# A change to a kernel

A Trainium2 kernel in Tile for eight cores. Each change is traced through the code before it is run; then its result is given, and at the end why.

## The inputs

From the reference program:

~~~python
kernel_name = 'mk_conv_preact_d1_conv_nchw256_336103'
~~~

The reference program's inputs, by name, type and shape, before any split over the cores:

~~~text
x: bfloat16 [32, 256, 56, 56]
L0_conv_qk_w: bfloat16 [512, 256]
L0_conv_v_w: bfloat16 [256, 256]
~~~

## The kernel

This version passes the check below.

~~~python
import concourse.bass as bass
from concourse import mybir
from concourse.libnrt import PhysicalAddress, get_dma_mask_from_physical
from concourse.masks import make_identity
from concourse.replica_groups import logical_to_physical_core_id
BF = mybir.dt.bfloat16
F32 = mybir.dt.float32
AF = mybir.ActivationFunctionType
OP = mybir.AluOpType
POOL = mybir.EngineType.Pool
NIMG = 4
HW = 3136
SLOTS = 3
EPS = 1e-5
SCALE = 64 ** (-0.5)
def input_shard_spec():
    return {}
class Main:
    def __init__(self, tc, ins, outs):
        self.tc, self.nc = tc, tc.nc
        self.x, self.wqk, self.wv = ins["x"], ins["L0_conv_qk_w"], ins["L0_conv_v_w"]
        self.out = outs[0]
    def pools(self, es):
        tc = self.tc
        e = es.enter_context
        self.cst = e(tc.sbuf_pool(name="cst", bufs=1))
        self.xp = e(tc.sbuf_pool(name="xp", bufs=2))
        self.xt_p = e(tc.sbuf_pool(name="xt_p", bufs=3))
        self.up = e(tc.sbuf_pool(name="up", bufs=2))
        self.vp = e(tc.sbuf_pool(name="vp", bufs=2))
        self.np_ = e(tc.sbuf_pool(name="natp", bufs=6))
        self.pp = e(tc.sbuf_pool(name="pp", bufs=8))
        self.sp = e(tc.sbuf_pool(name="sp", bufs=2))
        self.ps = e(tc.psum_pool(name="ps", bufs=1))
        self.turn = 0
    def consts(self):
        nc, cst = self.nc, self.cst
        self.ident = cst.tile([128, 128], BF, name="ident")
        make_identity(nc, self.ident[:])
        self.G = cst.tile([128, 128], F32, name="G")
        nc.vector.memset(self.G[:], 0.125)
        g3 = self.G[:].rearrange("p (g e) -> p g e", e=8)
        nc.gpsimd.affine_select(
            out=g3, in_=g3, compare_op=OP.is_ge, fill=0.0, base=0,
            pattern=[[-8, 16], [0, 8]], channel_multiplier=1,
        )
        nc.gpsimd.affine_select(
            out=g3, in_=g3, compare_op=OP.is_ge, fill=0.0, base=7,
            pattern=[[8, 16], [0, 8]], channel_multiplier=-1,
        )
        self.nhalf = cst.tile([128, 2], F32, name="nhalf")
        nc.vector.memset(self.nhalf[:], -0.5)
        self.Z = cst.tile([128, 80], BF, name="Z")
        nc.vector.memset(self.Z[:], 0.0)
        nc.vector.memset(self.Z[:, 15:16], 1.0)
        self.Z0 = cst.tile([128, 64], BF, name="Z0")
        nc.vector.memset(self.Z0[:], 0.0)
        nc.vector.memset(self.Z0[:, 0:1], 1.0)
        nc.vector.memset(self.Z0[:, 16:64], 1.0)
        self.B = cst.tile([128, 16, 64], BF, name="B")
        nc.vector.tensor_tensor(
            out=self.B[:],
            in0=self.ident[:, 0:16].unsqueeze(2).to_broadcast([128, 16, 64]),
            in1=self.ident[:, 64:80].unsqueeze(2).to_broadcast([128, 16, 64]),
            op=OP.add,
        )
    def weights(self):
        nc, cst = self.nc, self.cst
        raw = cst.tile([128, 6, 256], BF, name="wraw")
        nc.scalar.dma_start(out=raw[:, 0:4, :], in_=self.wqk.rearrange("(b p) c -> p b c", p=128))
        nc.scalar.dma_start(out=raw[:, 4:6, :], in_=self.wv.rearrange("(b p) c -> p b c", p=128))
        self.WT = cst.tile([128, 2, 768], BF, name="WT")
        for ct in range(2):
            for b in range(6):
                ps = self.psum("psW", BF)
                nc.tensor.transpose(ps[:, 0:128], raw[:, b, ct * 128:(ct + 1) * 128], self.ident[:])
                nc.scalar.copy(self.WT[:, ct, b * 128:(b + 1) * 128], ps[:, 0:128])
    def psum(self, name, dt=F32):
        self.turn += 1
        return self.ps.tile([128, 512 if dt == F32 else 1024], dt, name=name, tag=f"u{self.turn % 8}")
    def load(self, n):
        nc = self.nc
        xt = self.xt_p.tile([128, 2, HW], BF, name="xt")
        src = self.x[bass.ds(self.pid * NIMG + n, 1)].rearrange("o (t p) h w -> p (o t) (h w)", p=128)
        for ct in range(2):
            nc.sync.dma_start(out=xt[:, ct, :], in_=src[:, ct, :])
        return xt
    def norm_steps(self, xt, img, split=False):
        nc, sp = self.nc, self.sp
        bn = sp.tile([128, 2, 7, 6], F32, name="bn")
        mv = sp.tile([128, 2, 2], F32, name="mv")
        def stat(ct, a):
            nc.vector.bn_stats(bn[:, ct, a, :], xt[:, ct, a * 448:(a + 1) * 448])
        def finish():
            nbn = 1 if split else 2
            for ct in range(nbn):
                nc.vector.bn_aggr(mv[:, ct, :], bn[:, ct].rearrange("p a s -> p (a s)"))
            sq = sp.tile([128, 2, 1], F32, name="sq")
            nc.vector.tensor_tensor(out=sq[:, 0:nbn], in0=mv[:, 0:nbn, 0:1], in1=mv[:, 0:nbn, 0:1], op=OP.mult)
            nc.vector.tensor_tensor(out=mv[:, 0:nbn, 1:2], in0=mv[:, 0:nbn, 1:2], in1=sq[:, 0:nbn], op=OP.add)
            if split:
                nc.vector.tensor_scalar(out=mv[:, 1, :], in0=sums[:], scalar1=1.0 / HW, scalar2=None, op0=OP.mult)
            gp = self.psum("psG")
            nc.tensor.matmul(gp[:, 0:4], self.G[:], mv[:].rearrange("p a s -> p (a s)"), start=True, stop=True)
            gm = sp.tile([128, 2, 2], F32, name="gm")
            nc.vector.tensor_copy(gm[:].rearrange("p a s -> p (a s)"), gp[:, 0:4])
            var = sp.tile([128, 2, 1], F32, name="var")
            nc.vector.tensor_tensor(out=var[:], in0=gm[:, :, 0:1], in1=gm[:, :, 0:1], op=OP.mult)
            nc.vector.scalar_tensor_tensor(
                out=var[:], in0=gm[:, :, 1:2], scalar=EPS, in1=var[:], op0=OP.add, op1=OP.subtract
            )
            rs = sp.tile([128, 2, 1], F32, name="rs")
            nc.gpsimd.tensor_tensor(out=rs[:], in0=var[:], in1=self.nhalf[:].unsqueeze(2), op=OP.pow)
            nb = sp.tile([128, 2, 1], F32, name="nb")
            nc.vector.scalar_tensor_tensor(
                out=nb[:], in0=gm[:, :, 0:1], scalar=-1.0, in1=rs[:], op0=OP.mult, op1=OP.mult
            )
            img["xn"] = self.xp.tile([128, 2, HW], BF, name="xn")
            img["coef"] = rs, nb
        def scale(ct):
            rs, nb = img["coef"]
            nc.vector.tensor_scalar(
                out=img["xn"][:, ct, :], in0=xt[:, ct, :], scalar1=rs[:, ct, :], scalar2=nb[:, ct, :],
                op0=OP.mult, op1=OP.add,
            )
        if split:
            sums = sp.tile([128, 2], F32, name="sums")
            junk = self.xp.tile([128, 2, HW], BF, name="xn")
            nc.scalar.activation(junk[:, 0, :], xt[:, 1, :], AF.Copy, accum_out=sums[:, 0:1])
            nc.scalar.activation(junk[:, 1, :], xt[:, 1, :], AF.Square, accum_out=sums[:, 1:2])
        return [lambda ct=ct, a=a: stat(ct, a) for ct in range(1 if split else 2) for a in range(7)] + [
            finish, lambda: scale(0), lambda: scale(1)
        ]
    def proj_steps(self, u, img, order):
        nc, up = self.nc, self.up
        t = u["t"]
        first = u["n"] == 0 and t == 0
        def wide(nm):
            u[nm] = up.tile([128, HW + 16], BF, name=nm)
            nc.gpsimd.memset(u[nm][:, HW:HW + 16], 0.0)
        def remote(which, a):
            return u[which + "r"][:, 0:HW].rearrange("p (i j a b) -> p a i j b", i=8, j=8, a=7)[:, a]
        def close(which, a, s):
            z5 = u[which + "c"][:, 0:HW].rearrange("p (i j a b) -> p i a j b", i=8, j=8, a=7)
            s4 = s.rearrange("p (r j b) -> p r j b", r=8, j=8)
            return (
                (z5[:, a, a:7], s4[:, 0:7 - a]),
                (z5[:, a + 1, 0:a + 1], s4[:, 7 - a:8]),
            )
        def step(which, a):
            if a == 0 and which != "q":
                wide(which + "r")
                wide(which + "c")
            elif a == 0:
                u["q"] = up.tile([128, HW], BF, name="q")
            ob = {"q": t, "k": 2 + t, "v": 4 + t}[which]
            ps = self.psum("psP")[:, 0:448]
            for ct in range(2):
                nc.tensor.matmul(
                    ps, self.WT[:, ct, ob * 128:(ob + 1) * 128],
                    img["xn"][:, ct, a * 448:(a + 1) * 448], start=(ct == 0), stop=(ct == 1),
                )
            if which == "q":
                nc.scalar.activation(u["q"][:, a * 448:(a + 1) * 448], ps, AF.Copy)
                return
            if first:
                s3 = ps.rearrange("p (i b j) -> p i j b", i=8, b=7)
                if which == "k":
                    nc.vector.tensor_copy(remote("k", a), s3)
                    for d, s in close("k", a, ps):
                        nc.scalar.activation(d, s, AF.Copy)
                else:
                    nc.scalar.activation(remote("v", a), s3, AF.Relu)
                    for d, s in close("v", a, ps):
                        nc.vector.tensor_scalar(out=d, in0=s, scalar1=0.0, scalar2=None, op0=OP.max)
                return
            nat = self.np_.tile([128, 448], BF, name="nat")
            nc.scalar.activation(nat[:], ps, AF.Relu if which == "v" else AF.Copy)
            nc.gpsimd.tensor_copy(remote(which, a), nat[:].rearrange("p (i b j) -> p i j b", i=8, b=7))
            for d, s in close(which, a, nat[:]):
                nc.gpsimd.tensor_copy(d, s)
        return [lambda w=w, p=p: step(w, p) for w, p in order]
    def windows(self, u, kind, w):
        r, j = w
        o = (r * 8 + j) * 49
        x = "rc"[kind]
        k, v = u["k" + x][:, o:o + 64], u["v" + x][:, o:o + 64]
        if kind == 0:
            q = u["q"][:].rearrange("p (a i b j) -> p i j a b", a=7, i=8, b=7)[:, r, j]
        else:
            q = u["q"][:].rearrange("p (i a j b) -> p i j a b", i=8, a=7, j=8)[:, r, j]
        return q, k, v
    def vt_step(self, u, kind, b):
        nc = self.nc
        u["vt", kind, b] = vt = [self.vp.tile([128, 8, 64], BF, name=f"vt{h}") for h in range(2)]
        for h in range(2):
            ps = self.psum("psV", BF)
            for j in range(8):
                for c in range(2):
                    v = self.windows(u, kind, (2 * b + c, j))[2]
                    nc.tensor.transpose(
                        ps[64 * c:64 * c + 64, j * 64:(j + 1) * 64], v[64 * h:64 * h + 64],
                        self.ident[64 * h:64 * h + 64, 64 * h:64 * h + 64],
                    )
            dst = vt[h][:].rearrange("p j d -> p (j d)")
            if h == 0:
                nc.vector.tensor_copy(dst, ps[:, 0:512])
            else:
                nc.scalar.activation(dst, ps[:, 0:512], AF.Copy)
    def s_step(self, u, kind, b):
        nc = self.nc
        S = [self.psum("psS") for _ in range(2)]
        for j in range(8):
            for h in range(2):
                for c in range(2):
                    q, k, _ = self.windows(u, kind, (2 * b + c, j))
                    nc.tensor.matmul(
                        S[h][64 * c:64 * c + 64, j * 49:(j + 1) * 49], k[64 * h:64 * h + 64],
                        q[64 * h:64 * h + 64], start=True, stop=True, skip_group_check=True,
                    )
        u["P", kind, b] = P = [self.pp.tile([128, 392], BF, name=f"P{h}") for h in range(2)]
        for h in range(2):
            nc.scalar.activation(P[h][:], S[h][:, 0:392], AF.Exp, scale=SCALE)
    def den_step(self, u, kind):
        nc = self.nc
        D = [self.psum("psD") for _ in range(2)]
        for b in range(4):
            P = u["P", kind, b]
            for qt in range(4):
                i = qt * 4 + b
                for r in range(2):
                    for h in range(2):
                        first = b == 0 and qt == 0
                        sel = self.Z0[64 * r:64 * r + 49, :] if first else self.Z[64 * r:64 * r + 49, 15 - i:79 - i]
                        nc.tensor.matmul(
                            D[r][64 * h:64 * h + 64, 0:98], sel, P[h][64 * r:64 * r + 49, qt * 98:(qt + 1) * 98],
                            start=first, stop=(b == 3 and qt == 3),
                        )
        u["rec", kind] = rec = [self.sp.tile([128, 98], BF, name=f"rec{r}") for r in range(2)]
        ln = [self.sp.tile([128, 98], F32, name=f"ln{r}") for r in range(2)]
        for r in range(2):
            nc.scalar.activation(ln[r][:], D[r][:, 0:98], AF.Ln)
        for r in range(2):
            nc.scalar.activation(rec[r][:], ln[r][:], AF.Exp, scale=-1.0)
    def rb_step(self, u, kind, b):
        nc = self.nc
        rec, P = u["rec", kind], u["P", kind, b]
        rb = [self.psum("psR") for _ in range(2)]
        for qt in range(4):
            i = qt * 4 + b
            for h in range(2):
                for c in range(2):
                    nc.tensor.matmul(
                        rb[h][64 * c:64 * c + 64, qt * 98:(qt + 1) * 98], self.B[64 * h:64 * h + 64, i, :],
                        rec[c][64 * h:64 * h + 64, :], start=True, stop=True, skip_group_check=True,
                    )
        for h in range(2):
            nc.vector.tensor_tensor(out=P[h][:], in0=P[h][:], in1=rb[h][:, 0:392], op=OP.mult)
    def av_step(self, u, kind, b):
        nc = self.nc
        P, vt = u["P", kind, b], u["vt", kind, b]
        o = [self.psum("psA") for _ in range(2)]
        for j in range(8):
            for c in range(2):
                for h in range(2):
                    oc = o[c][64 * h:64 * h + 64, 0:392]
                    if kind == 0:
                        oc = oc.rearrange("p (a b j) -> p j a b", a=7, b=7)[:, j]
                    else:
                        oc = oc.rearrange("p (a j b) -> p j a b", a=7, j=8)[:, j]
                    nc.tensor.matmul(
                        oc, vt[h][64 * c:64 * c + 49, j, :], P[h][64 * c:64 * c + 49, j * 49:(j + 1) * 49],
                        start=True, stop=True, skip_group_check=True,
                    )
        first = kind == u["kinds"][0]
        dst = u["to"][:]
        src = u["xt"][:, u["t"], :] if first else dst
        for c in range(2):
            r = 2 * b + c
            if kind == 0:
                v = "p (a i w) -> p i a w"
                d, s = (z.rearrange(v, a=7, i=8)[:, r] for z in (dst, src))
                o3 = o[c][:, 0:392].rearrange("p (a w) -> p a w", a=7)
            else:
                d, s = (z[:, 392 * r:392 * r + 392] for z in (dst, src))
                o3 = o[c][:, 0:392]
            nc.vector.tensor_tensor(out=d, in0=o3, in1=s, op=OP.add)
    def send(self, p, u, b):
        nc, tc, cc = self.nc, self.tc, self.cc
        n, t = u["n"], u["t"]
        sl = slice(784 * b, 784 * b + 784)
        slot = p % SLOTS
        land, came, free = self.land[slot], cc.sems[slot], cc.sems[SLOTS + slot]
        for arm in tc.SwitchCoreId([POOL], n=128):
            r = arm.logical % 8
            l0 = arm.logical - r
            phys = [logical_to_physical_core_id(l0 + s) for s in range(8)]
            if r == 0:
                if p == 0:
                    cc.wait_entry_barrier(synchronizes=[z[:] for z in self.land])
                if p >= SLOTS:
                    self.credit(arm, phys, free, land)
                masks = [get_dma_mask_from_physical(phys[s], phys[0]) for s in range(1, 8)]
                cc.wait_inc(came, sum(bin(m).count("1") for m in masks), acquire=[land[:]])
            else:
                if p >= SLOTS:
                    cc.wait_inc(free, 1, block_collective=True)
                pa = PhysicalAddress.from_phys(phys[0])
                cc.remote_dma(
                    land[:, r - 1, :], u["to"][:, sl], remote_sem=came, pid=pa.pnc, routing_id=pa.rid,
                    dma_engine_mask=get_dma_mask_from_physical(phys[r], phys[0]),
                )
        with tc.If(self.pid == 0):
            o = self.out.rearrange("(s n) c h w -> c s n (h w)", n=NIMG)[t * 128:(t + 1) * 128, :, n, sl]
            nc.sync.dma_start(out=o[:, 0], in_=u["to"][:, sl])
            nc.sync.dma_start(out=o[:, 1:8], in_=land[:])
    def credit(self, arm, phys, free, land):
        for s in range(1, 8):
            pa = PhysicalAddress.from_phys(phys[s])
            mask = get_dma_mask_from_physical(phys[0], phys[s])
            self.cc.remote_sem_update(
                free, pid=pa.pnc, routing_id=pa.rid, dma_engine_mask=mask & -mask, release=[land[:]]
            )
    def run(self):
        from contextlib import ExitStack
        nc, tc = self.nc, self.tc
        with ExitStack() as es:
            es.enter_context(nc.allow_low_precision(reason="bf16 reciprocals of fp32 sums"))
            self.pools(es)
            self.pid = nc.sync.partition_id()
            nc.scalar.preload_act_table_set("natural_log_exp_and_others")
            self.consts()
            self.land = [self.cst.tile([128, 7, 784], BF, name=f"land{i}") for i in range(SLOTS)]
            self.cc = es.enter_context(tc.collective(
                replica_groups=[list(range(8))], shared_outs=[z[:] for z in self.land], sems=2 * SLOTS
            ))
            with tc.manual_schedule(engines={
                mybir.EngineType.PE, mybir.EngineType.Activation, mybir.EngineType.DVE, POOL
            }):
                self.body()
    def body(self):
        imgs = [{} for _ in range(NIMG)]
        imgs[0]["xt"] = self.load(0)
        self.weights()
        for s in self.norm_steps(imgs[0]["xt"], imgs[0], True):
            s()
        units = [dict(n=n, t=t, kinds=(0, 1)) for n in range(NIMG) for t in range(2)]
        units[0]["kinds"] = (1, 0)
        by_chunk = [(w, a) for a in range(7) for w in ("k", "q", "v")]
        by_kind = [(w, a) for w in ("k", "q", "v") for a in range(7)]
        todo = self.proj_steps(units[0], imgs[0], by_chunk)
        for s in todo[0:6]:
            s()
        todo = todo[6:]
        batches = [(u, k, b) for u in units for k in u["kinds"] for b in range(4)]
        N = len(batches)
        plan = {}
        for m in range(1, NIMG):
            imgs[m]["xt"] = None
            for i in range(17):
                at = min(i // 3, 7) if m == 1 else 16 * (m - 1) - 8 + min(i, 13) + max(0, i - 14)
                plan.setdefault(at, []).append((m, i))
        steps_of = {}
        def load(m):
            imgs[m]["xt"] = self.load(m)
            steps_of[m] = self.norm_steps(imgs[m]["xt"], imgs[m])
        load(1)
        load(2)
        sends = {}
        for ui, u in enumerate(units):
            for b in range(4):
                at = 8 * ui + 11 + 2 * b if ui < 7 else 8 * ui + 11 + b
                at = max(at, 14 + 2 * b) if ui == 0 else at
                sends.setdefault(at, []).append((u, b))
        pieces = 0
        for g in range(N + 7):
            for v, b in sends.get(g, []):
                self.send(pieces, v, b)
                pieces += 1
            if g < N:
                u, k, b = batches[g]
                it, ui = g % 8, g // 8
                if it == 0:
                    u["xt"] = imgs[u["n"]]["xt"]
                    u["to"] = self.up.tile([128, HW], BF, name="to")
                    if ui > 0 and ui + 1 < len(units):
                        todo = self.proj_steps(units[ui + 1], imgs[units[ui + 1]["n"]], by_kind)
                if ui == 0 and it == 3:
                    todo = self.proj_steps(units[1], imgs[0], by_kind)
                cnt = (3, 6, 6, 4, 4, 4, 4, 5)[it] if ui == 0 else (2, 3, 3, 3, 2, 3, 3, 2)[it]
                steps, todo = todo[0:cnt], todo[cnt:]
                if g == 20:
                    load(3)
            else:
                steps = []
            if ui == 0 and it < 3:
                for s in steps:
                    s()
                steps = []
            if g < N:
                self.s_step(u, k, b)
            if 0 <= g - 5 < N:
                self.rb_step(*batches[g - 5])
            for s in steps[0:1]:
                s()
            if g % 4 == 0 and 0 < g <= N:
                self.den_step(*batches[g - 1][0:2])
            if 0 <= g - 6 < N:
                u6, k6, b6 = batches[g - 6]
                self.av_step(u6, k6, b6)
            for s in steps[1:]:
                s()
            if 0 <= g - 5 < N:
                self.vt_step(*batches[g - 5])
            for m, i in plan.get(g, []):
                steps_of[m][i]()
def kernel(tc, ins, outs):
    Main(tc, ins, outs).run()
~~~

## The check

Each version is built for the chip and then run in the instruction-level simulator with its race detector on. The run must end, and the outputs must be finite and agree with the reference within bounds. A version can fail by a data race, a semaphore race, a deadlock, NaN or inf, wrong values, a read of memory that it has not written, or a refusal by the build. The simulator fills memory that was never written with NaN and refuses most reads of bytes that still belong to an earlier tile. Tile gives a tile its slot at its first write; tiles of one tag take their slots in the order in which the code first writes them, while other ready work may be reordered; a deadlock over slots is found when the kernel is built.

## Change 1, to the kernel above

~~~diff
--- before.py
+++ after.py
@@ -299,12 +299,12 @@
                 if p == 0:
                     cc.wait_entry_barrier(synchronizes=[z[:] for z in self.land])
                 if p >= SLOTS:
-                    self.credit(arm, phys, free, land)
+                    cc.remote_sem_update_broadcast(free, release=[land[:]])
                 masks = [get_dma_mask_from_physical(phys[s], phys[0]) for s in range(1, 8)]
                 cc.wait_inc(came, sum(bin(m).count("1") for m in masks), acquire=[land[:]])
             else:
                 if p >= SLOTS:
-                    cc.wait_inc(free, 1, block_collective=True)
+                    cc.wait_inc(free, 2, block_collective=True)
                 pa = PhysicalAddress.from_phys(phys[0])
                 cc.remote_dma(
                     land[:, r - 1, :], u["to"][:, sl], remote_sem=came, pid=pa.pnc, routing_id=pa.rid,
@@ -314,13 +314,6 @@
             o = self.out.rearrange("(s n) c h w -> c s n (h w)", n=NIMG)[t * 128:(t + 1) * 128, :, n, sl]
             nc.sync.dma_start(out=o[:, 0], in_=u["to"][:, sl])
             nc.sync.dma_start(out=o[:, 1:8], in_=land[:])
-    def credit(self, arm, phys, free, land):
-        for s in range(1, 8):
-            pa = PhysicalAddress.from_phys(phys[s])
-            mask = get_dma_mask_from_physical(phys[0], phys[s])
-            self.cc.remote_sem_update(
-                free, pid=pa.pnc, routing_id=pa.rid, dma_engine_mask=mask & -mask, release=[land[:]]
-            )
     def run(self):
         from contextlib import ExitStack
         nc, tc = self.nc, self.tc
~~~

### Trace

1. The diff, in order.
   - Hunk 1, rank 0 arm of `send`: `self.credit(arm, phys, free, land)` becomes `cc.remote_sem_update_broadcast(free, release=[land[:]])`. It touches semaphore `free = cc.sems[SLOTS + slot]` and buffer `land[slot]`.
   - Hunk 1, other arm: `cc.wait_inc(free, 1, ...)` becomes `cc.wait_inc(free, 2, ...)`.
   - Hunk 2: `credit` is deleted. No tile, tag, bank, shape or data index changes.

2. Calls by hand. There are 8 units with 4 pieces each, so `pieces` runs 0 to 31.
   - p=0, 1, 2 use slots 0, 1, 2 with no credit.
   - p=3 uses slot 0, `free = cc.sems[3]`, and is the first credit.
   - p=16 uses slot 1, `cc.sems[4]`.
   - p=31 uses slot 1 again.
   Both arms test `p >= SLOTS`, so 29 updates on rank 0 meet 29 waits on each of ranks 1 to 7. No piece has one without the other.

3. Does anything still need the deleted function? Its one caller was the replaced line. `phys` is still used for `masks` and `pa`, and `arm` for `r` and `l0`. No dangling name remains.

4. What did the old update deliver? `mask & -mask` keeps the lowest set bit, so one DMA engine posted one increment, matching `wait_inc(free, 1)`. The `came` wait sums set bits of the masks, so the unit throughout is one increment per engine. The new wait therefore needs exactly two per receiver per broadcast.

5. Does the broadcast deliver two? Its body and defaults are not printed, and the Trainium skill does not say. The skill's DMA page gives 16 SDMA engines per NeuronCore, and the replica group is `list(range(8))`. Sixteen engines shared over eight destinations is two each, which agrees with the constant but does not prove it. One each would leave p=3 on ranks 1 to 7 waiting for ever; more than two would let a later wait be met by leftovers. No printed line contradicts two.

6. Can increments for two credits of one slot mix? On slot 0 the first credit is at p=3 and the second at p=6.
   - A peer sends p=3 only after `wait_inc(free, 2)`, which consumes both increments of that credit.
   - Its `remote_dma` then raises `came` on rank 0, which waits for the whole sum before it reads `land`.
   - The p=6 update carries `release=[land[:]]`, so it follows those reads.
   Both increments of p=3 are thus consumed before any of p=6 is sent. The same chain holds between p=28 and p=31 on slot 1. A wait for two from two engines needs no order between the engines, since only the full count passes.

7. Does dropping seven separate releases lose a guard on `land`? The reader is `nc.sync.dma_start(out=o[:, 1:8], in_=land[:])` of piece p-3, traced before piece p's send. The one remaining call releases the same whole region, so the broadcast is held behind the same read. The landing bytes cannot be overwritten early through this path.

8. Could the broadcast's members jam? Only rank 0 executes it inside its `SwitchCoreId` arm, as it alone executed `credit`. Receivers need only their wait, which names the same semaphore. Position is kept too: rank 0 updates before its `came` wait, so a peer's credit for a piece never waits on that same peer's data of that piece. No cycle appears.

9. Does rank 0 receive its own increments? If the broadcast includes the sender, `free` on rank 0 would rise by two each time. The rank 0 arm never waits on `free`, so no local wait could be met by them. Whether the builder objects to an unconsumed count is not shown.

10. Are the transposes a hazard beside remote writes? The skill's hang page warns about crossbar DMA transposes in flight with remote semaphore writes. The transposes here are `nc.tensor.transpose` on the PE, and no DMA call carries a transpose, so that condition is absent.

11. Weighing. Credit and wait pair at every piece, the release covers the same bytes, and successive credits on a slot are chained through `came`. The riskiest new access is the broadcast's increment of `free`, met by `cc.wait_inc(free, 2, block_collective=True)`. Its count is consistent with sixteen engines over eight members but rests on an unprinted helper. If that count fell short, the first failure would be a hang at p=3. The printed lines favour a pass.

Verdict before the run: it passes the check (chance of passing: 64 in 100).

### Result

The version failed with a semaphore race.

~~~text
concourse.bass_interp.WorkerRaceCondition: Worker process crashed during simulation: 1 (exit code 1)
Worker 1 raised bass_rust.SemaphoreRace: SP (I-49364) waits for semaphore $105 collective_4_88 >= 20, which can be met by core 0 (I-3892) (incremented it to 2) and also by Pool (I-35084) (incremented it to 40): on hardware the wait may pass after either.
~~~

## Trying a fix

Step 9 found this self-increment but dismissed it. Core 0's broadcast takes its own free semaphore to 2. Rank 0 announces nothing, so the join pads its arm by 2 per credit. Ten credits give 20 remote plus 20 from Pool, the message's 40; SP's final wait for 20 likely sits on core 0 in worker 1.

~~~diff
--- before.py
+++ after.py
@@ -301,4 +301,5 @@
                 if p >= SLOTS:
                     cc.remote_sem_update_broadcast(free, release=[land[:]])
+                    cc.wait_inc(free, 2, block_collective=True)
                 masks = [get_dma_mask_from_physical(phys[s], phys[0]) for s in range(1, 8)]
                 cc.wait_inc(came, sum(bin(m).count("1") for m in masks), acquire=[land[:]])
~~~

Every arm now announces 2 per credit, so the join has nothing to pad and the total stays at 20 or 18 by slot. The blocking wait puts rank 0's next broadcast after its own two increments. The new risk is a hang if that wait is not fed; it follows the broadcast, which needs only the store of piece p-3, and the message shows that core 0 is reached. Two per receiver remains inferred for the peers. Chance of passing: 85 in 100.

The patched version passed the check.

The pass confirms that rank 0 receives its own two increments and that announcing them closes the race; the patched version was not run on a chip. The broadcast stays. `block_collective=True` adds more order than the fault needs: rank 0's later sends, signals and waits are held until its own increments land. The forecast's "needs only the store of piece p-3" is too narrow: from the second credit on, whatever its slot, the broadcast also follows rank 0's earlier blocking waits.

## Why change 1 failed

The deciding rule is a settled one, not in the message: a switch's join pads each arm up to the largest total that any arm announces on a semaphore, and every announced count is waited for at the end. Padding was harmless before the change because `credit` looped `for s in range(1, 8)`: no remote increment reached rank 0's `free`.

No data depends on that wait.

The trace in hindsight. Step 9 raised the right question and closed it with "The rank 0 arm never waits on `free`, so no local wait could be met by them." It assumed that an arm without a printed wait leaves none. The two arms announce different totals on one `free`, so the join and the end of the kernel supply what the arm does not print.

Step 5 looked for a wrong count of two; the patched version keeps two, so that was not the fault. Step 8's "Only rank 0 executes it" is true of issuing and overlooks receiving. Step 11's "Credit and wait pair at every piece" holds, for the pieces that carry a credit, on ranks 1 to 7 only: the increments that rank 0 receives have no declared count in its arm.

To carry over. When a loop of updates to named peers becomes a broadcast, check whether the sender now receives the increment too, and whether its own switch arm announces that count as the receivers' arms do.
